# A change to a kernel

A Trainium2 kernel in raw Bass. Each change is traced through the code before it is run; then its result is given, and at the end why.

## The inputs

From the reference program:

~~~python
kernel_name = 'mk_seq_postln_d1_jaxref_r8_3904c6'
_drawn_inputs = setup_inputs
def setup_inputs(seed: int=0):
    np.random.seed(seed)
    _w = jnp.asarray
    def _L0_attn_setup():
        import jax, jax.numpy as jnp
        import numpy as np
        D_MODEL, N_HEADS, BATCH, SEQ = (128, 16, 2, 256)
        def get_freqs(seq, n_dim):
            inv_freq = 1.0 / 10000.0 ** (jnp.arange(0, n_dim, 2, dtype=jnp.float32) / n_dim)
            pos = jnp.arange(seq, dtype=jnp.float32)
            return pos[:, None] * inv_freq[None, :]
        def rope(x, freq):
            cos = jnp.cos(freq)[None, :, None, :]
            sin = jnp.sin(freq)[None, :, None, :]
            x1, x2 = (x[..., ::2], x[..., 1::2])
            r1 = x1 * cos - x2 * sin
            r2 = x1 * sin + x2 * cos
            return jnp.stack([r1, r2], axis=-1).reshape(x.shape)
        key = jax.random.key(seed)
        ks = jax.random.split(key, 5)
        w_scale = 0.01
        return {'x': jax.random.normal(ks[0], (BATCH, SEQ, D_MODEL), dtype=jnp.float32), 'qw': jax.random.normal(ks[1], (D_MODEL, D_MODEL), dtype=jnp.float32) * w_scale, 'kw': jax.random.normal(ks[2], (D_MODEL, D_MODEL), dtype=jnp.float32) * w_scale, 'vw': jax.random.normal(ks[3], (D_MODEL, D_MODEL), dtype=jnp.float32) * w_scale, 'ow': jax.random.normal(ks[4], (D_MODEL, D_MODEL), dtype=jnp.float32) * w_scale}
    _L0_attn_in = _L0_attn_setup()
    def _L0_ffn_setup():
        import jax, jax.numpy as jnp
        import numpy as np
        B, S, D, F, E, K = (4, 256, 128, 512, 4, 2)
        key = jax.random.key(seed)
        k = jax.random.split(key, 6)
        x = jax.random.normal(k[0], (B, S, D), jnp.float32)
        router_w = jax.random.normal(k[1], (D, E), jnp.float32) * D ** (-0.5)
        router_b = jnp.zeros((E,), jnp.float32)
        w1 = jax.random.normal(k[2], (E, D, F), jnp.float32) * 0.02
        w3 = jax.random.normal(k[3], (E, D, F), jnp.float32) * 0.02
        w2 = jax.random.normal(k[4], (E, F, D), jnp.float32) * 0.02
        return {'x': x, 'router_w': router_w, 'router_b': router_b, 'w1': w1, 'w3': w3, 'w2': w2}
    _L0_ffn_in = _L0_ffn_setup()
    _d = {'L0_attn_x': _L0_attn_in['x'], 'L0_attn_qw': _L0_attn_in['qw'], 'L0_attn_kw': _L0_attn_in['kw'], 'L0_attn_vw': _L0_attn_in['vw'], 'L0_attn_ow': _L0_attn_in['ow'], 'L0_ffn_router_w': _L0_ffn_in['router_w'], 'L0_ffn_router_b': _L0_ffn_in['router_b'], 'L0_ffn_w1': _L0_ffn_in['w1'], 'L0_ffn_w3': _L0_ffn_in['w3'], 'L0_ffn_w2': _L0_ffn_in['w2']}
    _x0 = _d['L0_attn_x']
    _d['L0_attn_x'] = jax.random.normal(jax.random.fold_in(jax.random.key(seed), 1), (2, 1024, 128), dtype=_x0.dtype)
    del _x0
    return _d
def setup_inputs(seed=0):
    import zlib
    import numpy as np
    out = dict(_drawn_inputs(seed))
    spreads = {'L0_ffn_router_b': (0.0, 0.8)}
    factors = {'L0_attn_qw': 8.0,
     'L0_attn_kw': 8.0,
     'L0_attn_vw': 8.0,
     'L0_attn_ow': 8.0,
     'L0_ffn_router_w': 8.0,
     'L0_ffn_w1': 6.408,
     'L0_ffn_w3': 6.392,
     'L0_ffn_w2': 6.372}
    for name, (base, spread) in spreads.items():
        noise = np.random.default_rng([zlib.crc32(name.encode()), seed]).standard_normal(out[name].shape)
        drawn = base * np.exp(spread * noise) if base else spread * noise
        out[name] = jnp.asarray(drawn.astype(out[name].dtype))
    for name, factor in factors.items():
        out[name] = (out[name] * factor).astype(out[name].dtype)
    return out
~~~

## The kernel

This version passes the check below. Parts that the changes do not touch are left out, as marked.

~~~python
from contextlib import ExitStack
import numpy as np
import concourse.bass as bass
from concourse import mybir
F32 = mybir.dt.float32
F32R = mybir.dt.float32r
BF16 = mybir.dt.bfloat16
ALU = mybir.AluOpType
ACT = mybir.ActivationFunctionType
AX = mybir.AxisListType
P = 128
B, S, D = 2, 1024, 128
H = 16
DH = D // H
E, F = 4, 512
T = B * S
EPS = 1e-5
GH = 4
QD = P // GH
NG = H // GH
GROUPS = B * NG
CH = 512
NC = S // CH
CHUNKS = T // CH
TI = CH // P
# ... lines 26 to 38 left out
FT = F // P
UNITS = E * FT
# ... lines 41 to 48 left out
T_TILES = [(c, kt) for c in range(NC) for kt in range(TI * (c + 1))]
# ... lines 50 to 56 left out
SB = 3
TB = 2
HB = 4
PB = 4
C_STEPS = 15
# ... lines 62 to 73 left out
E_LAST = 3
# ... lines 75 to 134 left out
def steady_plan(order, done=0):
# ... lines 136 to 138 left out
    tiles, use, plan = iter(T_TILES[done + 1 if done else 0:]), iter(range(len(order))), []
# ... lines 140 to 154 left out
PROLOGUE = stage_plan(True, False)
STEADY = steady_plan(STEADY_ORDER)
assert [sum(x[0] == k for x in STEADY) for k in ("S", "T", "PV", "MROWS", "NORM")] == [NS, NT, NPV, 2, 2]
FIRST = steady_plan(FIRST_ORDER, done=TI - 1)
LAST = stage_plan(False, True)
SMALL = sum(x[0] in ("MROWS", "NORM") for x in STEADY)
STAGES = [PROLOGUE, FIRST] + [STEADY] * (GROUPS - 2) + [LAST]
JOBS = [(s, step) for s, plan in enumerate(STAGES) for step in plan if step[0] in ("S", "MROWS", "NORM")]
JOB = {x: i for i, x in enumerate(JOBS)}
NJOBS = len(JOBS)
LAST_JOBS = sum(s < GROUPS for s, _ in JOBS)
def last_score(s, c):
    return JOB[s, ("S", *S_UNITS[sum(SEG_S[:c + 1]) - 1])]
def last_norm(s, c):
    at = [JOB[x] for x in JOBS if x[1][:2] == ("NORM", c) and x[0] <= s
          and (x[0] < s or ("OCOPY", c, 0) in STAGES[s] and STAGES[s].index(x[1]) < STAGES[s].index(("OCOPY", c, 0)))]
    return at[-1] + 1 if at else 0
PIECE = 3 * E * F // (GROUPS - 2)
# ... lines 173 to 184 stand in the diff
    ctx = ExitStack()
    with ctx:
        def sb(name, shape, dt=F32):
            return ctx.enter_context(nc.sbuf_tensor(name, shape, dt))
        def sem(name):
            return ctx.enter_context(nc.semaphore(name))
# ... lines 191 to 194 left out
        o_bank, small_bank = ps("o_bank"), ps("small_bank")
        bank = [*low, *(t[:, i, :] for t in t_bank for i in range(2)), o_bank, small_bank]
        job_bank = [low[0], low[1], small_bank]
        def halves(ch, e):
            parts = 2 if (ch, e) == (CHUNKS - 1, E - 1) else 1
            return [slice(k * CH // parts, (k + 1) * CH // parts) for k in range(parts)]
        def ring(s, step):
            return small_bank if s == GROUPS else job_bank[JOB[s, step] % SB]
# ... lines 203 to 208 stand in the diff
        tri = sb("tri", [P, 2, E * E])
        wqk = sb("wqk", [P, 4, D])
        wv, wo = sb("wv", [P, D]), sb("wo", [P, D])
        rw, rb = sb("rw", [P, E]), sb("rb", [P, E])
        xT = sb("xT", [P, T])
        x_res = sb("x_res", [P, T // P, D])
# ... lines 215 to 224 left out
        num = sb("num", [P, PB, GH, CH])
# ... lines 226 to 239 left out
        max_part = [sb(f"max_part{c}", [P, PARTS, NPR, NB], BF16) for c in range(NC)]
        max_rows = [sb(f"max_rows{c}", [NPR * PARTS * NB, P], BF16) for c in range(NC)]
        o_sb = [sb(f"o_sb{c}", [P, CH]) for c in range(NC)]
        rden = sb("rden", [P, NC, TI, GH])
        merged = sb("merged", [P, GROUPS + 1, S // P, QD])
        v_tok = sb("v_tok", [P, T // P, D])
# ... lines 246 to 264 stand in the diff
        ld_w = sem("ld_w")
        zeros_stored = sem("zeros_stored")
        ops_filled = sem("ops_filled")
        q_loaded = [[sem(f"q_loaded{u}{c}") for c in range(NC)] for u in range(2)]
        k_loaded = [[sem(f"k_loaded{u}{c}") for c in range(NC)] for u in range(2)]
        v_laid = [sem(f"v_laid{u}") for u in range(2)]
        rot_ready, proj_ready, turned, roped_ready, rest_ready = (sem(n) for n in (
            "rot_ready", "proj_ready", "turned", "roped_ready", "rest_ready"))
        part_ready = [sem(f"part_ready{r}") for r in range(PARTS)]
        last_z = sem("last_z")
        late_turned, late_step, late_ready = sem("late_turned"), sem("late_step"), sem("late_ready")
        parts_stored = [[sem(f"parts_stored{i}{x}") for x in "qk"] for i in range(CHUNKS)]
        v_proj, v_cleared, v_copied = (sem(n) for n in ("v_proj", "v_cleared", "v_copied"))
        job_ready, job_read = sem("job_ready"), sem("job_read")
        t_ready, t_exped = sem("t_ready"), sem("t_exped")
        masked, pv_done, o_copied = sem("masked"), sem("pv_done"), sem("o_copied")
        max_split, max_joined, split_step, ident_cast = sem("max_split"), sem("max_joined"), sem("split_step"), sem("ident_cast")
# ... lines 282 to 290 stand in the diff
        f_w2 = sem("f_w2")
        c_step, f_step = sem("c_step"), sem("f_step")
        f_var, f_rstd, f_z = sem("f_var"), sem("f_rstd"), sem("f_z")
        out_stored = sem("out_stored")
        def load_table(eng, c):
            cols = slice(c * CH, (c + 1) * CH)
            eng.dma_start(cos_sb[:, cols], cos_t[:, cols]).then_inc(ld_tab[c], 16)
            eng.dma_start(sin_sb[:, cols], sin_t[:, cols]).then_inc(ld_tab[c], 16)
# ... lines 299 to 308 left out
        def load_k(eng, n, u, c):
            cols = slice(c * CH, (c + 1) * CH)
            by_pair = k_dram[n * GH * DH:(n + 1) * GH * DH, :, cols].rearrange("(p i d) r t -> i (d r) p t", p=NPR, i=2)
            for i in range(2):
                eng.dma_start(k_op[u][i * HR:i * HR + KROWS, :, cols], by_pair[i, :, :, :]).then_inc(k_loaded[u][c], 16)
        block = ctx.enter_context(nc.Block())
        @block.sync
        def _(sp):
# ... lines 317 to 367 left out
            def stage(plan, s, u, load=False):
                n = s - 1
                v = 1 - u
                for step in plan:
                    if step[0] == "MROWS":
                        send_rows(s, step, u if step[1] == 0 else v)
                    if not load:
                        continue
                    if step == ("T", 1, 0, 0, 0):
                        sp.wait_ge(t_ready, NT * n + SEG_T[0])
                        if s + 1 == NG:
                            for ch in range(NC, CHUNKS):
                                for stored in parts_stored[ch]:
                                    sp.wait_ge(stored, PARTS * 16)
                        load_q(sp, s + 1, v, 0)
                        if s == 2:
                            for block_n in range(PROJ_FIRST, 2 * CHUNKS):
                                store(block_n)
                    if step == ("T", 1, TI, 0, 0):
                        sp.wait_ge(t_ready, NT * n + T_END[2 * TI - 1])
                        load_k(sp, s + 1, v, 0)
                        sp.wait_ge(w_split, 1 + n)
                        sp.dma_start(w_raw[:, :], w_all[:, bass.ds(n * PIECE, PIECE)]).then_inc(ld_w, 16)
                    if step == ("END",):
# ... lines 392 to 404 stand in the diff
            for credit in (w_split,):
                pool.sem_inc(credit, 1)
            pool.memset(q_flat[0][:, :].bitcast(F32), 0.0).then_inc(ops_filled, 1)
            pool.memset(k_op[0][:, :, :], 1.0).then_inc(ops_filled, 1)
            def third_part(n):
# ... lines 410 to 412 left out
            def late_block(k):
                n, r = PROJ_FIRST + k // LATE_STEPS, k % LATE_STEPS
                at = n - PROJ_FIRST
                cols = slice(n // 2 % NC * CH, (n // 2 % NC + 1) * CH)
# ... lines 417 to 452 left out
            def split_max(s, c):
                first = 5 * (NC * s + c)
# ... lines 455 to 469 left out
            def stage(plan, n, u, split=False):
                done = 0
                for step in plan:
                    if step[0] == "S":
                        done += 1
                        if done in (SEG_S[0], NS):
                            split_max(n + 1, done // NS)
                        if (n + 1, done) in LATE_AT:
                            late_block(LATE_AT.index((n + 1, done)))
                    if 0 <= n < GROUPS - 1 and step == ("T", 1, 1, 0, 0):
                        pool.wait_ge(pv_done, PB + NPV * n)
                        lay_v((n + 1) % NG, (n + 1) // NG, u)
                    if step[0] == "C":
                        between(0, step[1], first=True)
                    if step[0] == "E":
                        experts(0, step[1])
                    if step[0] != "T":
                        continue
                    _, c, kt, h, ahead = step
                    if kt >= TI * c and h + 1 == GH // t_heads(c, kt):
                        t = T_TILES.index((c, kt))
                        off = t_off(c, kt)
                        pool.wait_ge(t_exped, TB + NT * (n + ahead) + T_END[t])
                        tile = num[:, t % PB, :, off:off + P]
                        pool.affine_select(out=tile, in_=tile, compare_op=ALU.is_ge, fill=0.0, base=0,
                                           pattern=[[0, GH], [1, P]], channel_multiplier=-1)\
                            .then_inc(masked, 1)
                    if split and step == ("T", 1, 0, 1, 0):
                        pool.wait_ge(w_hi_done, n)
                        pool.tensor_tensor(w_lo[:, bass.ds((n - 1) * PIECE, PIECE)], w_raw[:, :],
                                           w_hi[:, bass.ds((n - 1) * PIECE, PIECE)].bitcast(F32), ALU.subtract)\
                            .then_inc(w_split, 1)
# ... lines 502 to 505 left out
            third_part(PROJ_FIRST - 1)
            pool.wait_ge(v_cleared, 4)
            pool.wait_ge(v_copied, NC)
            lay_v(0, 0, 0)
            stage(PROLOGUE, -1, 0)
# ... lines 511 to 520 stand in the diff
            def experts(ch, n):
                if 1 <= n <= UNITS and not (ch == CHUNKS - 1 and n == UNITS):
                    m = n - 1
                    pool.wait_ge(f_hi, ch * UNITS + m + 1)
                    pool.wait_ge(f_w2, ch * UNITS + m + 1)
                    pool.tensor_tensor(hid_lo[:, m % HB, :], hid[:, m % HB, :], hid_hi[:, m % HB, :].bitcast(F32),
# ... lines 527 to 550 stand in the diff
        def _(act):
# ... lines 552 to 558 stand in the diff
                pair = wqk[:, i, :].rearrange("p (n two) -> p n two", two=2)
                turn = wqk[:, i + 1, :].rearrange("p (n two) -> p n two", two=2)
                act.activation(turn[:, :, 0], pair[:, :, 1], ACT.Copy, scale=-1.0)
                act.activation(turn[:, :, 1], pair[:, :, 0], ACT.Copy).then_inc(rot_ready, 1)
            def copy_v(ch):
                act.wait_ge(v_proj, ch + 1)
                act.activation(v_tok[:, ch * TI:(ch + 1) * TI, :].rearrange("p k d -> p (k d)"),
                               bank[2][:, :], ACT.Copy).then_inc(v_copied, 1)
            def second_part(n):
                act.wait_ge(rest_ready, n + 1)
                act.activation(rope_part(n, 1), roped[:, n % 2, :], ACT.Copy).then_inc(part_ready[1], 1)
            def first_part(n):
                act.wait_ge(roped_ready, n + 1)
                act.activation(rope_part(n, 0), roped[:, n % 2, :], ACT.Copy).then_inc(part_ready[0], 1)
            def copy_turns(n):
# ... lines 574 to 576 left out
                act.activation(late_turn[at][1], bank[pair + 1][:, :], ACT.Copy).then_inc(late_turned, 1)
# ... lines 578 to 604 left out
            def stage(plan, n, split=False):
# ... lines 606 to 644 left out
            def between(ch, b, c, r):
                turns = bank[7]
                if r == 0:
                    act.wait_ge(job_read, SB + NJOBS)
                    act.wait_ge(c_mgt, 1 + ch)
                    act.activation(mg_w[:, :].rearrange("p (i g r) -> p i g r", i=TI, g=NG),
                                   merged[:, bass.ds(b * NG + 1, NG), bass.ds(c * TI, TI), :]
                                   .rearrange("p g i r -> p i g r"), ACT.Copy).then_inc(c_mg, 1)
                if r == 1:
                    act.wait_ge(c_mgt, 1 + ch + 1)
                    act.wait_ge(c_y, 1 + ch)
                    act.activation(mg_t[:, :], turns[:, :], ACT.Copy).then_inc(c_mgs, 1)
                if r == 7:
                    act.wait_ge(c_x1t, 1 + ch + 1)
                    act.activation(x1_hi[ch], turns[:, :], ACT.Copy).then_inc(c_hi, 1)
# ... lines 660 to 670 stand in the diff
                    act.activation(gate_w[:, :, :], logits[:, :, :], ACT.Tanh).then_inc(c_tanh, 1)
            def experts_hi(ch, n):
                if 1 <= n <= UNITS:
                    m = n - 1
                    act.wait_ge(f_hid, ch * UNITS + m + 1 + 2)
                    act.wait_ge(f_w2, ch * UNITS + m + 1)
                    act.activation(hid_hi[:, m % HB, :], hid[:, m % HB, :], ACT.Copy).then_inc(f_hi, 1)
            def experts_silu(ch, n):
                if n < UNITS:
# ... lines 680 to 708 stand in the diff
            act.wait_ge(last_z, 1)
            act.dma_start(out[T - CH // 2:T, :].rearrange("(t p) d -> p t d", p=P), z_sb[:, TI // 2:TI, :])\
                .then_inc(out_stored, 16)
# ... lines 712 to 718 stand in the diff
                steps[0] += 1
                ins.then_inc(dve_step, 1)
                dve.wait_ge(dve_step, steps[0])
# ... lines 722 to 727 stand in the diff
            for u in range(2):
                dve.memset(v_op[u][:, :, :, DH:DH + 1], 1.0).then_inc(v_cleared, 1)
            def first_rest(n):
                dve.wait_ge(part_ready[0], n + 1)
                dve.tensor_tensor(roped[:, n % 2, :], roped[:, n % 2, :], rope_part(n, 0), ALU.subtract)\
                    .then_inc(rest_ready, 1)
            def turns_of(n):
                c = n // 2 % NC
                cols = slice(c * CH, (c + 1) * CH)
# ... lines 737 to 766 left out
            def stage(plan, s, chain):
                seen, done = set(), 0
                for step in plan:
                    if step[0] == "S":
                        _, c, prs, j, half = step
# ... lines 772 to 794 left out
                    if step[0] == "MROWS":
                        _, c, use = step
                        dve.wait_ge(job_ready, JOB[s, step] + 1)
                        dve.tensor_copy(max_rows[c][:, :], ring(s, step)[0:NPR * PARTS * NB, 0:P]).then_inc(job_read, 1)
                    if step[0] == "NORM":
# ... lines 800 to 804 left out
                        dve.wait_ge(dve_step, chain + 1)
                        chain = chain + 1
                        dve.tensor_tensor(
# ... lines 808 to 810 left out
                            ALU.mult).then_inc(job_read, 1)
# ... lines 812 to 815 left out
            CHAIN_0, CHAIN = 0, NC
            base = steps[0]
            stage(PROLOGUE, 0, base)
            for s in range(1, GROUPS):
                stage(STAGES[s], s, base + CHAIN_0 + (s - 1) * CHAIN)
            last_base = base + CHAIN_0 + (GROUPS - 1) * CHAIN
# ... lines 822 to 834 stand in the diff
            def between(ch, r, first=False):
                C_CHAIN = 1 + 2 * TI + 12
                turns = bank[0] if first else bank[7]
                def then(ins, k):
                    ins.then_inc(c_step, 1)
                    dve.wait_ge(c_step, ch * C_CHAIN + k)
                k = 1 + 2 * TI
                if first and r == 0:
                    dve.wait_ge(job_read, SB + LAST_JOBS)
                    dve.wait_ge(c_mgt, 1 + ch)
                    dve.tensor_copy(mg_w[:, :].rearrange("p (i g r) -> p i g r", i=TI, g=NG),
                                    merged[:, 1:1 + NG, 0:TI, :].rearrange("p g i r -> p i g r")).then_inc(c_mg, 1)
                if first and r == 1:
                    dve.wait_ge(c_mgt, 1 + ch + 1)
                    dve.wait_ge(c_y, 1 + ch)
                    dve.tensor_copy(mg_t[:, :], turns[:, :]).then_inc(c_mgs, 1)
                if r == 1:
                    dve.wait_ge(c_y, 1 + ch + 1)
                    then(dve.tensor_tensor(resid[:, :], turns[:, :],
                                           x_res[:, bass.ds(ch * TI, TI), :].rearrange("p i d -> p (i d)"), ALU.add), 1)
# ... lines 855 to 866 stand in the diff
                if r == 7:
                    dve.wait_ge(c_hi, 1 + ch + 1)
                    dve.tensor_tensor(x1_lo[ch], turns[:, :],
                                      x1_hi[ch].bitcast(F32), ALU.subtract).then_inc(c_lo, 1)
                a = logits[:, :, :].unsqueeze(2).broadcast_to([P, TI, E, E])
                z = logits[:, :, :].unsqueeze(3).broadcast_to([P, TI, E, E])
# ... lines 873 to 875 left out
                if first and r == 8:
                    dve.wait_ge(c_log, 1 + ch)
                    dve.wait_ge(c_lo, 1 + ch + 1)
                    dve.tensor_copy(x1_tw[:, :], turns[:, :]).then_inc(c_x1s, 1)
                if r == 9:
                    dve.wait_ge(c_log, 1 + ch + 1)
# ... lines 882 to 891 left out
                if r == 11:
# ... lines 893 to 897 left out
                    dve.scalar_tensor_tensor(logits[:, :, :], second[:, :].unsqueeze(2).broadcast_to([P, TI, E]), -0.5,
                                             logits[:, :, :], ALU.mult, ALU.add).then_inc(c_top, 1)
                if r == C_STEPS - 1:
                    dve.wait_ge(c_tanh, ch + 1)
                    dve.tensor_scalar(gate_w[:, :, :], gate_w[:, :, :], 0.5, 0.5, ALU.mult, ALU.add)\
                        .then_inc(c_done, 1)
                    dve.wait_ge(c_done, 1 + 2 * ch + 1)
                    dve.tensor_tensor(gates[:, bass.ds(ch * TI, TI), :], gate_w[:, :, :], chosen[:, :, :],
                                      ALU.mult).then_inc(c_done, 1)
                    dve.wait_ge(c_done, 1 + 2 * ch + 2)
            def experts(ch, n):
                if n < UNITS:
                    dve.wait_ge(f_silu, ch * UNITS + n + 1)
                    dve.wait_ge(f_lo, ch * UNITS + n + 1)
                    dve.tensor_tensor(hid[:, n % HB, :], bank[2 * (n % 2) + 1][:, :], silu_sb[:, n % 2, :],
                                      ALU.mult).then_inc(f_hid, 1)
                if ch == CHUNKS - 1 and n == UNITS:
                    m = n - 1
                    dve.wait_ge(f_lo, HB + ch * UNITS + m)
                    dve.wait_ge(f_hi, ch * UNITS + m + 1)
# ... lines 918 to 961 stand in the diff
        def _(pe):
            pe.wait_ge(causal_cleared, 1)
            for _ in range(WARM):
                pe.matmul(o_bank[:, 0:CH - QB], causal[:, 0:P], causal[:, 0:CH - QB], start=True, stop=True)
            for credit in (c_mgt, c_y, c_log, c_x1t):
                pe.sem_inc(credit, 1)
# ... lines 968 to 1000 left out
            def stage(plan, s, u, turn_u):
# ... lines 1002 to 1008 left out
                for step in plan:
                    if step[0] == "S":
                        _, c, prs, j, half = step
# ... lines 1012 to 1061 left out
                    if step[0] == "MROWS":
                        _, c, use = step
                        g = s if (c == 0 or plan is PROLOGUE) else n
                        pe.wait_ge(max_split, NC * g + c + 1)
                        pe.wait_ge(job_read, JOB[s, step] + (SB if s == GROUPS else 1))
# ... lines 1067 to 1069 left out
                    if step[0] == "NORM":
                        _, c, use = step
                        mine = c == 0 or use == SMALL - 1
                        pe.wait_ge(o_copied, 1 + NC * n + ((c + 1) if mine else 0))
                        pe.wait_ge(job_read, JOB[s, step] + (SB if s == GROUPS else 1))
                        for i in range(TI):
                            ins = pe.transpose(ring(s, step)[:, i * P:(i + 1) * P], o_sb[c][:, i * P:(i + 1) * P],
                                               ident[:, :])
                        ins.then_inc(job_ready, 1)
                    if step[0] == "C":
                        between(0, step[1] - 1, first=True)
                    if step[0] == "E":
# ... lines 1082 to 1088 stand in the diff
                if s == 0:
                    pe.wait_ge(ops_filled, 6)
            def between(ch, r, first=False):
                turns = bank[0] if first else bank[7]
                if r == 0:
                    pe.wait_ge(c_mg, ch + 1)
                    pe.wait_ge(c_top, 1 + ch)
                    for i in range(TI):
                        ins = pe.transpose(turns[:, i * P:(i + 1) * P], mg_w[:, i * P:(i + 1) * P], ident[:, :])
                    ins.then_inc(c_mgt, 1)
                if r == 1:
                    pe.wait_ge(c_mgs, 1 + ch + 1)
                    for i in range(TI):
                        ins = pe.matmul(turns[:, i * D:(i + 1) * D], mg_t[:, i * P:(i + 1) * P], wo[:, :],
                                        start=True, stop=True)
                    ins.then_inc(c_y, 1)
                if r == 6:
                    pe.wait_ge(c_x1, 1 + ch + 1)
                    for i in range(TI):
                        ins = pe.transpose(turns[:, i * P:(i + 1) * P], x1_w[:, i * P:(i + 1) * P], ident[:, :])
                    ins.then_inc(c_x1t, 1)
                if r == 8:
                    pe.wait_ge(c_x1s, ch + 1)
                    for i in range(TI):
                        ins = pe.matmul(turns[:, i * E:(i + 1) * E], x1_tw[:, i * P:(i + 1) * P], rw[:, :],
                                        start=True, stop=True)
                    ins.then_inc(c_log, 1)
            def experts(ch, n):
                if n < UNITS:
                    if n == 0:
                        pe.wait_ge(c_lo, 1 + ch + 1)
# ... lines 1120 to 1126 left out
                if W2_LAG <= n < UNITS + W2_LAG:
                    m = n - W2_LAG
                    e, f = divmod(m, FT)
                    if f == 0:
                        pe.wait_ge(f_eo, ch * E + e + 1)
                    pe.wait_ge(f_hi, ch * UNITS + m + 1)
                    at = slice(2 * E * F + m * P, 2 * E * F + (m + 1) * P)
                    for k, (ws, hs) in enumerate(((w_hi, hid_hi), (w_lo, hid_hi), (w_hi, hid_lo))):
                        if k == 2:
                            pe.wait_ge(f_lo, ch * UNITS + m + 1 + HB)
# ... lines 1137 to 1163 stand in the diff
    import concourse.bacc as bacc
    from concourse.bass_utils import run_bass_kernel_spmd
    x = np.ascontiguousarray(inputs["L0_attn_x"])
    tokens = x.reshape(T, D)
    w1 = inputs["L0_ffn_w1"].transpose(1, 0, 2).reshape(D, E * F)
    w3 = inputs["L0_ffn_w3"].transpose(1, 0, 2).reshape(D, E * F)
# ... lines 1170 to 1192 left out
~~~

## The check

Each version is built for the chip and then run in the instruction-level simulator with its race detector on. The run must end, and the outputs must be finite and agree with the reference within bounds. A version can fail by a data race, a semaphore race, a deadlock, NaN or inf, wrong values, a read of memory that it has not written, or a refusal by the build. The simulator fills memory that was never written with NaN and refuses most reads of bytes that still belong to an earlier tile.

## Change 1, to the kernel above

~~~diff
--- before.py
+++ after.py
@@ -173,12 +173,16 @@
 assert NPV % PB == 0
 W2_LAG = 3
 EO_STEP = FT - 1 + W2_LAG
-TR_STEP = Y_STEP = EO_STEP + 1
-STAT_STEP = Y_STEP + UNITS - FT + 1
+TR_STEP = EO_STEP + UNITS - FT + 1
+STAT_STEP = TR_STEP + 1
 VAR_STEP = RSTD_STEP = STAT_STEP + 1
 Z_STEP = VAR_STEP + 1
 HEAD = Z_STEP + 1 - UNITS
-assert C_STEPS <= UNITS and Y_STEP + UNITS > Z_STEP
+NEXT_AT = E_LAST
+def next_steps(n, i):
+    r = n - NEXT_AT
+    return [(i + 1 + r // UNITS, r % UNITS)] if i + 1 + r // UNITS < CHUNKS else []
+assert C_STEPS <= UNITS and EO_STEP + UNITS >= Z_STEP
 def transformer_block(nc, x_tok, x_feat, qw, kw, vw, ow, router_w, router_b, w_all,
                       cos_t, sin_t, ident_d, mask_d, tri_d, out):
     nc.disable_value_cache = True
@@ -203,6 +207,7 @@
         q_dram = nc.dram_tensor("q_scratch", (B * H * DH, PRODUCTS, S), BF16).ap()
         k_dram = nc.dram_tensor("k_scratch", (B * H * DH, PRODUCTS, S), BF16).ap()
         z_dram = nc.dram_tensor("zeros", (PARTS, S), BF16).ap()
+        g_dram = nc.dram_tensor("gate_scratch", (E, T), F32).ap()
         turns_sb = sb("turns_sb", [P, 2, S])
         cos_sb, sin_sb = turns_sb[:, 0, :], turns_sb[:, 1, :]
         ident, ident_b = sb("ident", [P, P]), sb("ident_b", [P, P], BF16)
@@ -246,19 +251,22 @@
         mg_w, mg_t, x1_w, x1_tw = (sb(n, [P, CH]) for n in ("mg_w", "mg_t", "x1_w", "x1_tw"))
         resid = sb("resid", [P, CH])
         causal, masked_s = resid, (mg_w, mg_t, x1_w)
-        x1 = xT[:, :].rearrange("p (t d) -> p t d", d=D)
         x1_hi = [q_flat[0][:, ch * CH:(ch + 1) * CH] for ch in range(CHUNKS)]
         x1_lo = [k_flat[ch // 2][:, ch % 2 * CH:(ch % 2 + 1) * CH] for ch in range(CHUNKS)]
-        stats, mv = sb("stats", [P, TI, 6]), sb("mv", [P, TI, 2])
-        veps, rstd, minus_half = sb("veps", [P, TI]), sb("rstd", [P, TI]), sb("minus_half", [P, TI])
+        stats, y_stats = (sb(n, [P, TI, 6]) for n in ("stats", "y_stats"))
+        mv, y_mv = (sb(n, [P, TI, 2]) for n in ("mv", "y_mv"))
+        veps, rstd, y_veps, y_rstd = (sb(n, [P, TI]) for n in ("veps", "rstd", "y_veps", "y_rstd"))
+        minus_half = sb("minus_half", [P, TI])
         logits = sb("logits", [P, TI, E])
         gt, ge = sb("gt", [P, TI, E, E]), sb("ge", [P, TI, E, E])
         rank, chosen = sb("rank", [P, TI, E]), sb("chosen", [P, TI, E])
         top, gate_w, second = sb("top", [P, TI]), sb("gate_w", [P, TI, E]), sb("second", [P, TI])
         gates = sb("gates", [P, T // P, E])
         hid_hi, hid_lo = q_flat[1][:, :].rearrange("p (n t) -> p n t", n=HB), sb("hid_lo", [P, HB, CH], F32R)
-        hid, silu_sb, eo_sb = num[:, 0, :, :], num[:, 1, 0:2, :], num[:, 1, 2:4, :]
-        y_sb, z_sb = (num[:, 2, i, :].rearrange("p (i d) -> p i d", i=TI) for i in range(2))
+        hid, silu_sb, gated = num[:, 0, :, :], num[:, 1, 0:2, :], num[:, 1, 2:4, :]
+        sum_t = num[:, 2, 0, :]
+        y_sb, z_sb = (num[:, 2, i, :].rearrange("p (i d) -> p i d", i=TI) for i in (2, 1))
+        gate_rows = [turns_sb[:, :, :].rearrange("p n (h t) -> p (n h) t", t=CH), num[:, 3, :, :]]
         ld_proj, ld_v, ld_res, ld_small = (sem(n) for n in ("ld_proj", "ld_v", "ld_res", "ld_small"))
         ld_tab = [sem(f"ld_tab{c}") for c in range(NC)]
         ld_x = [sem(f"ld_x{ch}") for ch in range(CHUNKS)]
@@ -282,9 +290,11 @@
         rows_loaded = [sem(f"rows_loaded{c}") for c in range(NC)]
         dve_step = sem("dve_step")
         w_split, w_hi_done, causal_cleared = sem("w_split"), sem("w_hi_done"), sem("causal_cleared")
-        c_mg, c_mgt, c_mgs, c_y, c_var, c_rstd, c_x1, c_x1t, c_hi, c_log, c_lo, c_tanh, c_store, c_top = (
+        c_mg, c_mgt, c_mgs, c_y, c_var, c_rstd, c_x1, c_x1t, c_hi, c_log, c_lo, c_tanh, c_top = (
             sem(n) for n in ("c_mg", "c_mgt", "c_mgs", "c_y", "c_var", "c_rstd", "c_x1", "c_x1t",
-                             "c_hi", "c_log", "c_lo", "c_tanh", "c_store", "c_top"))
+                             "c_hi", "c_log", "c_lo", "c_tanh", "c_top"))
+        g_stored, half_out = sem("g_stored"), sem("half_out")
+        g_loaded = [sem(f"g_loaded{i}") for i in range(2)]
         c_done, c_x1s = sem("c_done"), sem("c_x1s")
         f_ab, f_silu, f_hid, f_hi, f_lo, f_eo, f_tr, f_y = (sem(n) for n in (
             "f_ab", "f_silu", "f_hid", "f_hi", "f_lo", "f_eo", "f_tr", "f_y"))
@@ -392,13 +402,30 @@
                         sp.wait_ge(t_ready, NT * n + NT)
                         load_q(sp, s + 1, v, 1)
                         load_k(sp, s + 1, v, 1)
-            for s in range(1, GROUPS + 1):
-                stage(STAGES[s], s, s % 2, load=s < GROUPS - 1)
-            for ch in range(0, CHUNKS):
+            def spread_gates(ch):
+                cols = slice(ch * CH, (ch + 1) * CH)
+                sp.wait_ge(c_done, 1 + 2 * ch + 2)
+                for e in range(E):
+                    sp.dma_start(g_dram[e, cols].rearrange("(t p) -> p t", p=P),
+                                 gates[:, ch * TI:(ch + 1) * TI, e:e + 1].rearrange("p t e -> p (t e)"),
+                                 allow_slow_non_contiguous=True)\
+                        .then_inc(g_stored, 16)
+                sp.wait_ge(g_stored, 16 * E * (ch + 1))
+                sp.dma_start(gate_rows[ch % 2][:, :, :], g_dram[:, cols].partition_broadcast(P))\
+                    .then_inc(g_loaded[ch % 2], 16)
+            def store_out(ch):
                 tiles = TI // 2 if ch == CHUNKS - 1 else TI
                 sp.wait_ge(f_z, 1 + ch + 1)
                 sp.dma_start(out[ch * CH:ch * CH + tiles * P, :].rearrange("(t p) d -> p t d", p=P), z_sb[:, 0:tiles, :])\
                     .then_inc(out_stored, 16)
+            for s in range(1, GROUPS + 1):
+                stage(STAGES[s], s, s % 2, load=s < GROUPS - 1)
+            for ch in range(0, CHUNKS):
+                spread_gates(ch)
+                if ch == 0:
+                    continue
+                store_out(ch - 1)
+            store_out(CHUNKS - 1)
             sp.wait_ge(out_stored, 16 * (CHUNKS + 1) + 16)
         @block.gpsimd
         def _(pool):
@@ -511,10 +538,6 @@
             for n in range(GROUPS - 1):
                 stage(STAGES[n + 1], n, 1 - n % 2, split=n > 0)
             def between(ch, r, first=False):
-                if first and r == 9:
-                    pool.wait_ge(c_x1, 1 + ch + 1)
-                    pool.tensor_copy(x1[:, ch * TI:(ch + 1) * TI, :].rearrange("p i d -> p (i d)"), x1_w[:, :])\
-                        .then_inc(c_store, 1)
                 if r == 3:
                     pool.wait_ge(c_var, ch + 1)
                     pool.tensor_tensor(rstd[:, :], veps[:, :], minus_half[:, :], ALU.pow).then_inc(c_rstd, 1)
@@ -527,24 +550,28 @@
                                        ALU.subtract).then_inc(f_lo, 1)
                 if n == RSTD_STEP:
                     pool.wait_ge(f_var, ch + 1)
-                    pool.tensor_tensor(rstd[:, :], veps[:, :], minus_half[:, :], ALU.pow).then_inc(f_rstd, 1)
+                    pool.tensor_tensor(y_rstd[:, :], y_veps[:, :], minus_half[:, :], ALU.pow).then_inc(f_rstd, 1)
                 if ch == CHUNKS - 1 and n == Z_STEP:
                     pool.wait_ge(out_stored, ch * 16 + 16)
+                    pool.wait_ge(half_out, 1)
                     pool.wait_ge(f_rstd, ch + 1)
                     for i in range(TI // 2, TI):
-                        ins = pool.tensor_scalar(z_sb[:, i, :], y_sb[:, i, :], mv[:, i, 0:1], rstd[:, i:i + 1],
+                        ins = pool.tensor_scalar(z_sb[:, i, :], y_sb[:, i, :], y_mv[:, i, 0:1], y_rstd[:, i:i + 1],
                                                  ALU.subtract, ALU.mult)
                     ins.then_inc(last_z, 1)
             pool.wait_ge(ops_filled, 6)
             stage(LAST, GROUPS - 1, 0)
             for n in range(E_LAST, HEAD):
                 experts(0, n)
+                for step in next_steps(n, 0):
+                    between(*step)
             for i in range(0, CHUNKS - 1):
                 for n in range(HEAD, HEAD + UNITS):
                     if n >= UNITS:
                         experts(i + 1, n - UNITS)
                     experts(i, n)
-                    between(i + 1, n - HEAD)
+                    for step in next_steps(n, i):
+                        between(*step)
             for n in range(HEAD, Z_STEP + 1):
                 experts(CHUNKS - 1, n)
         @block.scalar
@@ -552,7 +579,7 @@
             for w, i in ((qw, 0), (kw, 2)):
                 act.dma_start(wqk[:, i, :], w).then_inc(ld_proj, 16)
             load_table(act, 0)
-            for credit in (c_hi, c_mgs, c_store, o_copied):
+            for credit in (c_hi, c_mgs, o_copied):
                 act.sem_inc(credit, 1)
             act.wait_ge(ld_proj, 32)
             for i in (0, 2):
@@ -660,11 +687,8 @@
                 if r == 8:
                     act.wait_ge(c_log, 1 + ch)
                     act.wait_ge(c_lo, 1 + ch + 1)
+                    act.wait_ge(f_y, (ch - 1) * E + 1)
                     act.activation(x1_tw[:, :], turns[:, :], ACT.Copy).then_inc(c_x1s, 1)
-                if r == 9:
-                    act.wait_ge(c_x1, 1 + ch + 1)
-                    act.activation(x1[:, bass.ds(ch * TI, TI), :].rearrange("p i d -> p (i d)"), x1_w[:, :], ACT.Copy)\
-                        .then_inc(c_store, 1)
                 if r == 12:
                     act.wait_ge(c_top, 1 + ch + 1)
                     act.wait_ge(c_done, ch * 2 + 1)
@@ -680,29 +704,30 @@
                     act.wait_ge(f_ab, ch * UNITS + n + 1)
                     act.wait_ge(f_hid, ch * UNITS + n + 1)
                     act.activation(silu_sb[:, n % 2, :], bank[2 * (n % 2)][:, :], ACT.Silu).then_inc(f_silu, 1)
-                if n >= EO_STEP and (n - EO_STEP) % FT == 0 and n < EO_STEP + UNITS:
-                    e = (n - EO_STEP) // FT
-                    act.wait_ge(f_w2, ch * UNITS + (FT * (e + 1) + HB))
-                    act.wait_ge(f_tr, ch * E + e + 1)
-                    for half in halves(ch, e):
-                        act.activation(eo_sb[:, e % 2, half], bank[4 + e % 2][:, half], ACT.Copy).then_inc(f_eo, 1)
-            act.sem_inc(f_eo, 2)
+                if ch == CHUNKS - 1 and n == STAT_STEP:
+                    act.wait_ge(f_tr, CHUNKS + 1)
+                    act.activation(y_sb[:, TI // 2:TI, :].rearrange("p i d -> p (i d)"), bank[7][:, CH // 2:CH], ACT.Copy)\
+                        .then_inc(half_out, 1)
             stage(LAST, GROUPS - 1)
+            def both(n, i):
+                steps = next_steps(n, i)
+                for ch, r in steps:
+                    if r == 1:
+                        between(ch, ch // NC, ch % NC, r)
+                experts_hi(i, n)
+                if n >= UNITS:
+                    experts_hi(i + 1, n - UNITS)
+                for ch, r in steps:
+                    if r != 1:
+                        between(ch, ch // NC, ch % NC, r)
+                experts_silu(i, n)
+                if n >= UNITS:
+                    experts_silu(i + 1, n - UNITS)
             for n in range(E_LAST, HEAD):
-                experts_hi(0, n)
-                experts_silu(0, n)
+                both(n, 0)
             for i in range(0, CHUNKS - 1):
                 for n in range(HEAD, HEAD + UNITS):
-                    if n == HEAD + 1:
-                        between(i + 1, (i + 1) // NC, (i + 1) % NC, 1)
-                    experts_hi(i, n)
-                    if n >= UNITS:
-                        experts_hi(i + 1, n - UNITS)
-                    if n != HEAD + 1:
-                        between(i + 1, (i + 1) // NC, (i + 1) % NC, n - HEAD)
-                    experts_silu(i, n)
-                    if n >= UNITS:
-                        experts_silu(i + 1, n - UNITS)
+                    both(n, i)
             for n in range(HEAD, Z_STEP + 1):
                 experts_hi(CHUNKS - 1, n)
                 experts_silu(CHUNKS - 1, n)
@@ -712,7 +737,7 @@
         @block.vector
         def _(dve):
             dve.memset(causal[:, 0:CH - QB], 0.0).then_inc(causal_cleared, 1)
-            for credit in (c_lo, c_done, c_x1, c_top, f_y, f_z):
+            for credit in (c_lo, c_done, c_x1, c_top, f_z):
                 dve.sem_inc(credit, 1)
             steps = [0]
             def step_done(ins, looped=None):
@@ -722,6 +747,7 @@
             dve.sem_inc(job_read, SB)
             dve.sem_inc(f_hid, 2)
             dve.sem_inc(f_lo, HB)
+            dve.sem_inc(f_eo, 2)
             for u in range(2):
                 dve.memset(v_op[u][:, :, :, :], 0.0).then_inc(v_cleared, 1)
             dve.wait_ge(v_cleared, 2)
@@ -822,13 +848,13 @@
             def statistics(src, step_sem):
                 for i in range(TI):
                     dve.bn_stats(stats[:, i, :], src(i)).then_inc(step_sem, 1)
-            def variance(step_sem, chain, var_sem):
+            def variance(step_sem, chain, var_sem, stats, mv, veps):
                 for i in range(TI):
                     dve.wait_ge(step_sem, chain + (i + 1))
                     dve.bn_aggr(mv[:, i, :], stats[:, i, :]).then_inc(step_sem, 1)
                 dve.wait_ge(step_sem, chain + 2 * TI)
                 dve.tensor_scalar(veps[:, :], mv[:, :, 1], EPS, None, ALU.add).then_inc(var_sem, 1)
-            def normalise(src, dst, done_sem, tiles=TI):
+            def normalise(src, dst, done_sem, mv, rstd, tiles=TI):
                 for i in range(tiles):
                     ins = dve.tensor_scalar(dst(i), src(i), mv[:, i, 0:1], rstd[:, i:i + 1], ALU.subtract, ALU.mult)
                 ins.then_inc(done_sem, 1)
@@ -855,12 +881,11 @@
                 if r == 2:
                     statistics(lambda i: resid[:, i * D:(i + 1) * D], c_step)
                 if r == 3:
-                    variance(c_step, ch * C_CHAIN + 1, c_var)
+                    variance(c_step, ch * C_CHAIN + 1, c_var, stats, mv, veps)
                 if r == 5:
                     dve.wait_ge(c_x1t, 1 + ch)
-                    dve.wait_ge(c_store, 1 + ch)
                     dve.wait_ge(c_rstd, ch + 1)
-                    normalise(lambda i: resid[:, i * D:(i + 1) * D], lambda i: x1_w[:, i * D:(i + 1) * D], c_x1)
+                    normalise(lambda i: resid[:, i * D:(i + 1) * D], lambda i: x1_w[:, i * D:(i + 1) * D], c_x1, mv, rstd)
                 if first and r == 7:
                     dve.wait_ge(c_x1t, 1 + ch + 1)
                     dve.tensor_copy(x1_hi[ch], turns[:, :]).then_inc(c_hi, 1)
@@ -918,44 +943,48 @@
                     dve.wait_ge(f_w2, ch * UNITS + m + 1)
                     dve.tensor_tensor(hid_lo[:, m % HB, :], hid[:, m % HB, :], hid_hi[:, m % HB, :].bitcast(F32),
                                       ALU.subtract).then_inc(f_lo, 1)
-                if n >= Y_STEP and (n - Y_STEP) % FT == 0 and n < Y_STEP + UNITS:
-                    e = (n - Y_STEP) // FT
-                    dve.wait_ge(f_y, 1 + ch * E + e)
+                if n >= EO_STEP and (n - EO_STEP) % FT == 0 and n < EO_STEP + UNITS:
+                    e = (n - EO_STEP) // FT
                     if e == 0:
-                        dve.wait_ge(f_z, ch + 1)
-                        dve.wait_ge(c_store, 1 + ch + 1)
+                        dve.wait_ge(g_loaded[ch % 2], 16 * (ch // 2 + 1))
+                        dve.wait_ge(c_x1s, ch + 1)
+                    dve.wait_ge(f_w2, ch * UNITS + FT * (e + 1) + HB)
+                    for k, half in enumerate(halves(ch, e)):
+                        dve.tensor_tensor(gated[:, e % 2, half], bank[4 + e % 2][:, half], gate_rows[ch % 2][:, e, half],
+                                          ALU.mult).then_inc(f_eo, 1)
+                    for k, half in enumerate(halves(ch, e)):
+                        dve.wait_ge(f_eo, 2 + ch * E + e + 1 + k)
+                        if e > 0:
+                            dve.wait_ge(f_y, ch * E + e)
+                        dve.tensor_tensor(sum_t[:, half], gated[:, e % 2, half], (sum_t if e else x1_tw)[:, half],
+                                          ALU.add).then_inc(f_y, 1)
+                if n == STAT_STEP:
                     for i in range(TI):
-                        k = i * P // (halves(ch, e)[0].stop)
-                        if i * P == halves(ch, e)[k].start:
-                            dve.wait_ge(f_tr, ch * E + e + 1 + 2 + k)
-                        before = y_sb[:, i, :] if e else \
-                            x1[:, bass.ds(ch * TI + i, 1), :].rearrange("p i d -> p (i d)")
-                        ins = dve.scalar_tensor_tensor(
-                            y_sb[:, i, :], bank[6 + k][:, i * D:(i + 1) * D],
-                            gates[:, bass.ds(ch * TI + i, 1), e:e + 1].rearrange("p i e -> p (i e)"),
-                            before, ALU.mult, ALU.add)
-                    ins.then_inc(f_y, 1)
-                if n == STAT_STEP:
-                    dve.wait_ge(f_y, 1 + ch * E + E)
-                    statistics(lambda i: y_sb[:, i, :], f_step)
+                        k = i * P // halves(ch, E - 1)[0].stop
+                        if i * P == halves(ch, E - 1)[k].start:
+                            dve.wait_ge(f_tr, ch + 1 + k)
+                        dve.bn_stats(y_stats[:, i, :], bank[6 + k][:, i * D:(i + 1) * D]).then_inc(f_step, 1)
                 if n == VAR_STEP:
-                    variance(f_step, ch * (2 * TI), f_var)
+                    variance(f_step, ch * (2 * TI), f_var, y_stats, y_mv, y_veps)
                 if n == Z_STEP:
                     dve.wait_ge(out_stored, ch * 16 + 16)
                     dve.wait_ge(f_rstd, ch + 1)
-                    normalise(lambda i: y_sb[:, i, :], lambda i: z_sb[:, i, :], f_z,
-                              TI // 2 if ch == CHUNKS - 1 else TI)
+                    normalise(lambda i: bank[6][:, i * D:(i + 1) * D], lambda i: z_sb[:, i, :], f_z,
+                              y_mv, y_rstd, TI // 2 if ch == CHUNKS - 1 else TI)
             dve.wait_ge(ld_small, 16 * 6)
             dve.wait_ge(ld_res, 16 * CHUNKS)
             stage(LAST, GROUPS, last_base)
             for n in range(E_LAST, HEAD):
                 experts(0, n)
+                for step in next_steps(n, 0):
+                    between(*step)
             for i in range(0, CHUNKS - 1):
                 for n in range(HEAD, HEAD + UNITS):
                     if n >= UNITS:
                         experts(i + 1, n - UNITS)
                     experts(i, n)
-                    between(i + 1, n - HEAD)
+                    for step in next_steps(n, i):
+                        between(*step)
             for n in range(HEAD, Z_STEP + 1):
                 experts(CHUNKS - 1, n)
         @block.tensor
@@ -1082,7 +1111,6 @@
                         if step[1] == 0:
                             pe.wait_ge(c_top, 2)
                             pe.sem_inc(f_w2, HB)
-                            pe.sem_inc(f_tr, 2)
                         experts(0, step[1])
             for s in range(GROUPS):
                 stage(STAGES[s], s, s % 2, s // 2 + 1)
@@ -1137,27 +1165,29 @@
                         ins = pe.matmul(bank[4 + e % 2][:, :], ws[:, at], hs[:, m % HB, :],
                                         start=f == 0 and k == 0, stop=f == FT - 1 and k == 2)
                     ins.then_inc(f_w2, 1)
-                if n >= TR_STEP and (n - TR_STEP) % FT == 0 and n < TR_STEP + UNITS:
-                    e = (n - TR_STEP) // FT
-                    pe.wait_ge(f_y, 1 + ch * E + e)
-                    for k, half in enumerate(halves(ch, e)):
-                        pe.wait_ge(f_eo, ch * E + e + 1 + 2 + k)
+                if n == TR_STEP:
+                    pe.wait_ge(f_z, ch + 1)
+                    for k, half in enumerate(halves(ch, E - 1)):
+                        pe.wait_ge(f_y, (ch + 1) * E + k)
                         for i in range(half.start, half.stop, P):
-                            ins = pe.transpose(bank[6 + k][:, i:i + P], eo_sb[:, e % 2, i:i + P], ident[:, :])
+                            ins = pe.transpose(bank[6 + k][:, i:i + P], sum_t[:, i:i + P], ident[:, :])
                         ins.then_inc(f_tr, 1)
             pe.wait_ge(job_read, SB + LAST_JOBS)
             pe.wait_ge(w_split, 1 + GROUPS - 2)
             pe.wait_ge(ld_small, 16 * 6)
             stage(LAST, GROUPS, 0, 0)
+            pe.wait_ge(job_read, SB + NJOBS)
             for n in range(E_LAST, HEAD):
                 experts(0, n)
-            pe.wait_ge(job_read, SB + NJOBS)
+                for step in next_steps(n, 0):
+                    between(*step)
             for i in range(0, CHUNKS - 1):
                 for n in range(HEAD, HEAD + UNITS):
                     if n >= UNITS:
                         experts(i + 1, n - UNITS)
                     experts(i, n)
-                    between(i + 1, n - HEAD)
+                    for step in next_steps(n, i):
+                        between(*step)
             for n in range(HEAD, Z_STEP + 1):
                 experts(CHUNKS - 1, n)
 def kernel(**inputs):
~~~

### Trace

1. The diff, hunk by hunk.
- Constants: `TR_STEP` = 6+16-4+1 = 19, `STAT_STEP` 20, VAR 21, Z 22, `HEAD` 7. `next_steps` is new.
- `g_dram` (E, T) F32 is added in DRAM.
- The `x1` view of `xT` goes. The statistics tiles split into `stats`/`y_stats`, `mv`/`y_mv`, `veps`/`y_veps` and `rstd`/`y_rstd`. `gated`, `sum_t`, `y_sb` and `z_sb` are views of `num`; `gate_rows` views `turns_sb` and `num[:, 3]`.
- Semaphores: `c_store` goes; `g_stored`, `half_out` and two `g_loaded` come.
- SP: `spread_gates` and `store_out`.
- Pool: the x1 copy goes; `y_rstd` and the last z use the new names.
- ACT: the `eo` copies go; a bank 7 copy at step 20 of the last chunk comes, with `both` and a new `f_y` wait.
- DVE: gating, the sum in feature layout, and statistics and normalise from PSUM. The `f_eo` credit moves here and the `f_y` credit goes.
- PE: one set of transposes per chunk, no `f_tr` credit, an earlier `job_read` wait.

2. Schedule. For i=0, n=3..6 give chunk 1, r=0..3. n=7..18 give r=4..15, and n=19..22 give chunk 2, r=0..3. For i=1, n=7 gives r = 4 of chunk 2. For i=2, n≥19 would be chunk 4 and gives nothing. Every chunk from 1 on gets each r once, in order, on all four engines. The assert is 22 >= 22 and holds.

3. Does chunk 1's early start collide with the attention tail in bank 7? PE has `pe.wait_ge(job_read, SB + NJOBS)` before n=3, and ACT waits for the same value before copying `merged`. PE at r=0 needs `c_mg` 2 and `c_top` 2 (credit plus chunk 0). ACT issues the `c_mg` copy at n=3 before its silu, and PE reaches r=0 after experts(0,3), which gave the `f_ab` that silu needs. At n=4, ACT's r=1 comes first and needs `c_mgt` 3, given by PE at n=3. PE's r=1 needs `c_mgs` 3. No cycle appears.

4. Gate transport. SP waits `c_done` 3, 5, 7, 9, against credit 1 plus two per chunk. Four stores add 64 to `g_stored`, and the wait is 64(ch+1), so all have landed before the broadcast reads. `g_loaded[0]` gets 16 then 32, and the DVE wait `16 * (ch // 2 + 1)` matches.
Shapes: `gates[:, 4 tiles, e]` is [128, 4] and the DRAM side `(t p) -> p t` is [128, 4]. The broadcast is [128, 4, 512], like both `gate_rows` views. Merging t (step 4) with e of size 1 describes one regular dimension. The element-wise descriptors are slow and carry the explicit allow argument.

5. May the gate rows be overwritten early? Chunk 2 reloads `turns_sb` after `c_done` 7, at i=1, n=17. Chunk 0's last read was at i=0, n=18, and DVE then passed a `f_eo` wait covering it. `num[:, 3]` gets chunk 3 after i=2, n=17, with its last chunk 1 read at i=1, n=18. First fills: the rope tables were last needed before the stored parts, on which SP waits in its stage. `num[:, 3]` is filled after chunk 1's `between`, which stands behind all of `job_read`, hence behind the last PV products.

6. Could SP's order hang? It is gates 0, gates 1, store 0, gates 2, store 1, gates 3, store 2, store 3. DVE needs gates 1 at i=0, n=22 inside experts(1,6), before Z of chunk 0. SP issues gates 1 before it waits for that Z, so this passes. Gates 2, needed at i=1, n=22, follows store 0, which needs `f_z` 2 from i=0, n=22. Gates 3 follows store 1 in the same way.

7. `f_eo`: credit 2, then one per expert. PE at expert e waits ch*4+e+1, which is the read of e-2 in the same bank. DVE's wait before the add is 2+ch*4+e+1+k. For the last expert k=1 gives 19, and increments total 2+17 = 19. DVE's `f_w2` wait at e=0 is 8 (credit 4 plus m=0..3), and PE does m=3 at n=6 without needing that DVE step.

8. `f_y` without credit: chunk 0 gives 1..4, chunk 3 gives 13, 14, 15, 16, 17. The in-place add at e waits ch*4+e, the previous expert. PE waits 4, 8, 12, then 16 and 17. These match.
`sum_t` is overwritten by the next chunk's e=0 at n=22. DVE passed `f_tr` >= ch+1 at n=20, so the transposes have read it.

9. `x1_tw` is now the residual. It is feature by token, as are the W2 outputs (`lhsT` is w2, moving operand is hid) and the gate rows, so the values agree. DVE waits `c_x1s` >= ch+1. ACT's next overwrite waits `f_y` >= (ch-1)*4+1: at ch=1 it wants 1, given at n=6, against its own step n=11. At ch=3 it wants 9, from i=1, n=22. Both are earlier in DVE order.

10. Removed waits. `c_store` protected `x1` and `x1_w`. Nothing copies `x1_w` any more, and its remaining reader, PE, is covered by `c_x1t`. The PE write to bank 6 now waits `f_z` >= ch+1, so the previous Z has read it; the credit opens chunk 0.
`y_veps` and `y_mv` no longer mix with `between`'s r=3..5. DVE rewrites `y_veps` only after `f_rstd` for the old one.

11. Tail. `f_tr` reaches 4 and 5. DVE takes tiles 0,1 from bank 6, then waits 5 and takes tiles 2,3 from bank 7. Pool cannot read PSUM, so ACT copies `bank[7][:, CH // 2:CH]` to `y_sb` and raises `half_out`, for which Pool waits. Pool's `out_stored` 64 is credit 16 plus three stores, and the final 96 is 16 plus five.
Is bank 7 shared there? ACT's copy and DVE's `bn_stats` of tiles 2,3 both start after `f_tr` 5 and nothing orders them. Both only read. The Trainium skill's PSUM page says reads against reads on one bank and quadrant also collide on silicon. No bytes change, so an ordinary race rule has no write to pair. Whether the detector applies the bank rule to two reads cannot be read from the code. This stays open.

12. Operands: DVE takes one PSUM input with SBUF `gate_rows`, and a PSUM source for `bn_stats` and `tensor_scalar`. Those are allowed. PE transposes fp32 `sum_t` from SBUF. Space grows by 160 bytes per partition, plus three semaphores net.

13. Weighing. Counts, reuse and order close everywhere except the two unordered reads of bank 7 in the last chunk. The riskiest new write is `gate_rows` over `turns_sb` and `num`, closed by `sp.wait_ge(c_done, 1 + 2 * ch + 2)`. The forecast is a pass, with a bank conflict on bank 7 as the main alternative.

Verdict before the run: it passes the check (chance of passing: 70 in 100).

### Result

The version failed with a data race.

~~~text
PsumBankConflict: PSUM bank conflict (core 0): Activation READ(small_bank) and the earlier DVE READ(small_bank) both use PSUM bank 7, partitions 0-31, and nothing orders them: the earlier instruction is DVE instruction #985 and engine Activation is only synchronized with DVE instructions through #981.
Prior Instruction I-3454 : DVE BNStats out=[dt.float32@y_stats_set+18:[[24, 128], [1, 6]]] in=[dt.float32@small_bank_set+384:[[512, 128], [1, 128]]]  update:S[f_step]++1
Current Instruction I-1978 : ACT Activation wait:S[f_tr]>=5 out=[dt.float32@num_set+5376:[[8192, 128], [1, 256]]] in=[dt.float32@small_bank_set+256:[[512, 128], [1, 256]], 0, 1, 0] func=ActivationFunctionType.Copy  update:S[half_out]++1
~~~

## Trying a fix

Step 11 left this fault open. DVE #985, `bn_stats` of tile 3 from `small_bank`+384, and the Activation copy from +256 wait only for `f_tr` 5. Activation is ordered through #981. The copy must follow the statistics; `f_var` 4 proves that, with no later increment.

~~~diff
--- before.py
+++ after.py
@@ -707,4 +707,5 @@
                 if ch == CHUNKS - 1 and n == STAT_STEP:
                     act.wait_ge(f_tr, CHUNKS + 1)
+                    act.wait_ge(f_var, CHUNKS)
                     act.activation(y_sb[:, TI // 2:TI, :].rearrange("p i d -> p (i d)"), bank[7][:, CH // 2:CH], ACT.Copy)\
                         .then_inc(half_out, 1)
~~~

`f_var` reaches 4 only after DVE has waited for all eight `f_step` increments of the last chunk, so both reads of bank 7 are over before the copy starts. DVE's variance needs nothing from that copy, and Pool waits for `half_out` only later, at `Z_STEP`, so no cycle appears. No count or space changes. The remaining risk is a fault in the last writes or wrong values, hidden until now. Chance of passing: 88 in 100.

The patched version passed the check.

The passing run confirms that the added `act.wait_ge(f_var, CHUNKS)` closes the reported conflict and builds no deadlock; nothing was run on a chip. It cures the fault, holding the copy slightly longer than needed: past `bn_aggr` and the `veps` step, where a wait for `f_step` 28, the last increment of the four `bn_stats`, would do (not run). "The copy must follow the statistics" is too strong: either order of the two reads would do.

## Why change 1 failed

The deciding rule is that two engines may not read one PSUM bank and quadrant unordered. The message applies it, and the Trainium skill's PSUM page measured ScalarE reads against VectorE reads raising `PSUM_COLLISION`, with wrong data. Before the change DVE alone took the transposed banks into `y_sb`, and Pool worked from there. A chip would be harmed whenever the two reads overlap in time (not run).

The trace in hindsight. The forecast went wrong at step 11. It found the exact pair and even recalled that reads collide on silicon, but then reasoned that a race rule has no write to pair, and step 13 forecast a pass. The result shows that the race detector reports a PSUM bank conflict between two reads. "No bytes change" is also false as comfort: the PSUM page says colliding readers mostly get wrong data.

The printed code sufficed: `f_tr` feeds both readers, while `half_out` was waited on only by Pool. The counts of steps 7 and 8 hold on recounting: `f_eo` ends at 19 and `f_y` at 17.

To carry over. When a change adds a PSUM read on a second engine, check that a semaphore orders it against every access of the other engines to that bank and quadrant, reads included; a shared producer semaphore orders neither reader against the other.
